# A change to a kernel

A Trainium2 kernel in raw Bass. Each change is traced through the code before it is run; then its result is given, and at the end why.

## The inputs

From the reference program:

~~~python
kernel_name = 'mk_perceiver_d2_seqx_r8_e46d29'
~~~

The reference program's inputs, by name, type and shape:

~~~text
x: float32 [64, 32, 128]
ctx_1024: float32 [64, 257, 128]
mask_Bx1x1xS2_fk0: float32 [64, 1, 1, 257]
mask_BxS2_bk0: bool [64, 257]
L0_xattn_Wq: float32 [128, 128]
L0_xattn_bq: float32 [128]
L0_xattn_Wk: float32 [128, 128]
L0_xattn_bk: float32 [128]
L0_xattn_Wv: float32 [128, 128]
L0_xattn_bv: float32 [128]
L0_xattn_Wo: float32 [128, 128]
L0_xattn_bo: float32 [128]
L0_attn_Wq: float32 [128, 128]
L0_attn_Wk: float32 [128, 64]
L0_attn_Wv: float32 [128, 64]
L0_attn_memory: float32 [64, 64]
L0_attn_memory_norm: float32 [64]
L0_attn_memory_weight: float32 [1]
L0_ffn_router_w: float32 [128, 8]
L0_ffn_router_b: float32 [8]
L0_ffn_w1: float32 [8, 128, 512]
L0_ffn_b1: float32 [8, 512]
L0_ffn_w2: float32 [8, 512, 128]
L0_ffn_b2: float32 [8, 128]
L1_xattn_Wq: float32 [128, 1024]
L1_xattn_Wkv: float32 [128, 2048]
L1_xattn_Wout: float32 [1024, 128]
L1_xattn_bout: float32 [128]
L1_xattn_g_media: float32 [128]
L1_xattn_b_media: float32 [128]
L1_xattn_g_latent: float32 [128]
L1_xattn_b_latent: float32 [128]
L1_attn_dw_w: float32 [128, 1, 4]
L1_attn_dw_b: float32 [128]
L1_attn_pw_w: float32 [128, 128]
L1_attn_pw_b: float32 [128]
L1_attn_ln1_g: float32 [128]
L1_attn_ln1_b: float32 [128]
L1_attn_f_w: float32 [384, 128]
L1_attn_f_b: float32 [384]
L1_attn_dp_w: float32 [128, 192]
L1_attn_ln2_g: float32 [128]
L1_attn_ln2_b: float32 [128]
L1_attn_mlp_w1: float32 [512, 128]
L1_attn_mlp_b1: float32 [512]
L1_attn_mlp_w2: float32 [128, 512]
L1_attn_mlp_b2: float32 [128]
L1_attn_ln3_g: float32 [128]
L1_attn_ln3_b: float32 [128]
L1_ffn_w_gate: float32 [512, 128]
L1_ffn_w_up: float32 [512, 128]
L1_ffn_w_down: float32 [128, 512]
~~~

## The kernel

This version passes the check below. Parts that the changes do not touch are left out, as marked.

~~~python
import concourse.bass as bass
from concourse import mybir
from contextlib import ExitStack
F32 = mybir.dt.float32
I32 = mybir.dt.int32
BF16 = mybir.dt.bfloat16
ALU = mybir.AluOpType
ACT = mybir.ActivationFunctionType
AXX = mybir.AxisListType.X
BATCH, LAT, D, CTX = 64, 32, 128, 257
TOK = BATCH * LAT
HEADS = 16
CHUNK = 512
NCH = TOK // CHUNK
TILES = TOK // 128
EPS = 1e-5
LOWEST = -3.3895313892515355e38
class Core:
    def __init__(self, nc, ctx):
        self.nc, self.ctx = nc, ctx
        self.bank = ctx.enter_context(nc.psum_tensor("bank", [128, 8, CHUNK], F32))
        self.xT = self.sb("xT", [128, TOK])
        self.yT = self.sb("yT", [128, TOK])
        self.ident = self.sb("ident", [128, 128])
# ... lines 25 to 31 left out
    def sb(self, name, shape, dt=F32, ctx=None):
        return (ctx or self.ctx).enter_context(self.nc.sbuf_tensor(name, shape, dt))
    def sem(self, name):
        return self.ctx.enter_context(self.nc.semaphore(name))
# ... lines 36 to 51 left out
        def sb(prefix, shapes, dt=F32):
            return {n: core.sb(f"{prefix}_{n}", shape, dt) for n, shape in shapes.items()}
# ... lines 54 to 121 left out
def layernorm(core, name, src, dst, gamma=None, beta=None, twice=False, room=None, fetch=None):
    nc = core.nc
    mean, var = core.bank[:, 0:4, :], core.bank[:, 4:8, :]
    with ExitStack() as own:
        sq, rstd = room or [core.sb(f"{name}_{n}", [128, TOK], ctx=own) for n in ("sq", "rstd")]
        mean_ready, centred, squared, var_ready, log_ready, rstd_ready, scaled = core.norm_sems
        before = core.norms * NCH
        core.norms += 1
        spent, spent_sems = core.spent, core.spent_sems
        core.spent, core.spent_sems = ExitStack(), []
# ... lines 132 to 161 left out
        def _(act):
            nc.scalar.preload_act_table_set("natural_log_exp_and_others")
            for s in range(NCH + 1):
# ... lines 165 to 167 left out
                if s >= 1:
                    act.wait_ge(var_ready, before + s)
                    nc.scalar.activation(chunk(rstd, s - 1), var[:, s - 1, :], ACT.Ln, bias=(core.eps_twice if twice else core.eps)[:, 0:1],
                                         scale=1.0 + EPS if twice else 1.0).then_inc(log_ready, 1)
                    act.wait_ge(log_ready, before + s)
                    nc.scalar.activation(chunk(rstd, s - 1), chunk(rstd, s - 1), ACT.Exp, scale=-0.5).then_inc(rstd_ready, 1)
def cross_attention_0(core, t):
    nc = core.nc
    DH, GROUPS, RING = D // HEADS, 4, 4
    QUADS = BATCH // RING
    layernorm(core, "ln0", core.xT, core.yT)
    with ExitStack() as own:
        sb = lambda n, s, dt=F32: core.sb(n, s, dt, own)
        sem = core.stage_sem
        w = core.weights
        wq, wk, wv, wo, bias, bv = (w.a[n] for n in ("wq", "wk", "wv", "wo", "bias", "bv"))
        qT, oT = sb("a_qT", [128, TOK]), sb("a_oT", [128, TOK])
        own_head = sb("a_own_head", [128, 4])
        vl, vlast = sb("a_vl", [BATCH, 128]), sb("a_vlast", [128, BATCH, GROUPS, DH])
        ctT, low = sb("a_ctT", [128, RING, CTX]), sb("a_low", [128, RING, CTX])
        kT, qb = sb("a_kT", [128, 2, CTX]), sb("a_qb", [128, 2, 4, LAT])
        v = sb("a_v", [128, 2, 2, 4, GROUPS, DH + 1])
        P, nmax = sb("a_p", [128, 2, GROUPS, CTX]), sb("a_nmax", [128, 2, GROUPS])
        pT = sb("a_pT", [128, 2, 2, GROUPS, 4, LAT])
        edge = sb("a_edge", [128, 2, GROUPS, DH + 1])
        osum, orecip = sb("a_osum", [128, GROUPS, DH + 1]), sb("a_orecip", [128, GROUPS])
        orow = sb("a_orow", [128, BATCH, GROUPS, DH])
        S = [core.bank[:, g, 0:CTX] for g in range(GROUPS)]
        TP = [core.bank[:, 4 + k, :] for k in range(2)]
        KP, VP = core.bank[:, 6, 0:CTX], core.bank[:, 7, 0:256]
        OP = core.bank[:, 7, 256:256 + GROUPS * (DH + 1)].rearrange("p (g d) -> p g d", g=GROUPS)
        q_made, q_copied, head_step, vl_made, vl_copied = (sem(f"a_{n}") for n in ("q_made", "q_copied", "head_step", "vl_made", "vl_copied"))
        vl_stored, vl_loaded, ones_made = sem("a_vl_stored"), sem("a_vl_loaded"), sem("a_ones_made")
        ct_loaded, low_loaded = ([sem(f"a_{n}_loaded{r}") for r in range(RING)] for n in ("ct", "low"))
        qb_made, k_made, k_copied, v_made, v_copied = (sem(f"a_{n}") for n in ("qb_made", "k_made", "k_copied", "v_made", "v_copied"))
        s_made, masked, exp_made, edge_made = (sem(f"a_{n}") for n in ("s_made", "masked", "exp_made", "edge_made"))
        t_made, t_copied, o_made, o_kept = (sem(f"a_{n}") for n in ("t_made", "t_copied", "o_made", "o_kept"))
        inverted, scaled, turned, out_made = (sem(f"a_{n}") for n in ("inverted", "scaled", "turned", "out_made"))
# ... lines 206 to 234 left out
        with nc.Block() as block:
# ... lines 236 to 267 left out
            def _(pool):
                def queries(i, r, first=False):
# ... lines 270 to 275 left out
                def edges(i, r, first):
# ... lines 277 to 280 left out
                    probs = P[:, r % 2, :, CTX - 1:CTX]
# ... lines 282 to 287 left out
                def body(i, first, last):
                    for r in range(RING):
                        edges(i, r, first)
                        if not (last and r >= 2):
                            queries(i, r + 2)
                peeled(pool, QUADS, body)
            @block.tensor
            def _(pe):
                def keys(i, r, first=False):
# ... lines 297 to 301 left out
                def values(i, r, first=False):
                    n = i * RING + r
                    if not first:
                        pe.wait_ge(o_kept, n - 1)
                    for k in range(2):
                        ins = nc.tensor.matmul(VP[:, 128 * k:128 * k + 128], ctT[:, r % RING, 128 * k:128 * k + 128], wv[:], start=True, stop=True)
                    ins.then_inc(v_made, 1)
                def scores(i, r, first=False):
                    n = i * RING + r
                    pe.wait_ge(k_copied, n + 1)
                    pe.wait_ge(qb_made, n + 1)
                    if not first:
                        pe.wait_ge(masked, n * GROUPS)
                    for g in range(GROUPS):
                        rows = slice(32 * g, 32 * g + 32)
                        nc.tensor.matmul(S[g], qb[rows, r % 2].rearrange("p h q -> p (h q)"), kT[rows, r % 2, :], start=True, stop=True).then_inc(s_made, 1)
                def transposes(i, r, first=False):
                    n = i * RING + r
                    pe.wait_ge(exp_made, (n + 1) * GROUPS)
                    if not first:
                        pe.wait_ge(t_copied, n * 2)
                    for k in range(2):
                        for g in range(GROUPS):
                            ins = nc.tensor.transpose(TP[k][:, 128 * g:128 * g + 128], P[:, r % 2, g, 128 * k:128 * k + 128], core.ident[:])
                        ins.then_inc(t_made, 1)
                def output(i, r, last=False):
                    n = i * RING + r
                    pe.wait_ge(t_copied, (n + 1) * 2)
                    pe.wait_ge(v_copied, n + (1 if last else 2))
                    if last:
                        pe.wait_ge(o_kept, n)
                    for g in range(GROUPS):
                        for k in range(2):
                            for h in range(4):
                                ins = nc.tensor.matmul(OP[32 * h:32 * h + 32, g, :], pT[:, r % 2, k, g, h, :], v[:, r % 2, k, h, g, :],
                                                       start=(k == 0), stop=(k == 1))
                    ins.then_inc(o_made, 1)
                def body(i, first, last):
                    for r in range(RING):
                        if not (last and r == RING - 1):
                            scores(i, r + 1)
                        if not (first and r == 0):
                            output(i, r - 1)
                        if not (last and r >= RING - 2):
                            keys(i, r + 2)
                        transposes(i, r, first and r == 0)
                        if not (last and r == RING - 1):
                            values(i, r + 1, first and r == 0)
# ... lines 350 to 356 left out
            def _(act):
                def exponential(i, r, g):
                    n = i * RING + r
                    act.wait_ge(masked, n * GROUPS + (g + 1))
                    nc.scalar.activation(P[:, r % 2, g, :], P[:, r % 2, g, :], ACT.Exp, bias=nmax[:, r % 2, g:g + 1], scale=-1.0).then_inc(exp_made, 1)
                def transposed(i, r, k, first):
                    n = i * RING + r
                    act.wait_ge(t_made, n * 2 + (k + 1))
                    if not (first and r < 2):
                        act.wait_ge(o_made, n - 1)
                    nc.scalar.activation(pT[:, r % 2, k].rearrange("p g h q -> p (g h q)"), TP[k], ACT.Copy).then_inc(t_copied, 1)
                def body(i, first, last):
                    for r in range(RING):
                        ahead = not (last and r == RING - 1)
                        if ahead:
                            for g in range(2):
                                exponential(i, r + 1, g)
                        for k in range(2):
                            transposed(i, r, k, first)
                        if ahead:
                            for g in range(2, GROUPS):
                                exponential(i, r + 1, g)
                for g in range(GROUPS):
                    exponential(0, 0, g)
                peeled(act, QUADS, body)
            @block.vector
            def _(dve):
                def mask(i, r, first=False):
                    n = i * RING + r
                    dve.wait_ge(low_loaded[r % RING], (i + r // RING) * 16 + 16)
                    if not first:
                        dve.wait_ge(t_made, (n - 1) * 2)
                        dve.wait_ge(edge_made, n - 1)
                    for g in range(GROUPS):
                        dve.wait_ge(s_made, n * GROUPS + (g + 1))
                        nc.vector.nop(nofuse=True)
                        nc.vector.tensor_tensor_reduce(P[:, r % 2, g, :], S[g], low[:, r % RING, :], -1.0, 3.4e38, ALU.add, ALU.min,
                                                       accum_out=nmax[:, r % 2, g:g + 1]).then_inc(masked, 1)
                def keys(i, r, first=False):
                    n = i * RING + r
                    dve.wait_ge(k_made, n + 1)
                    if not first:
                        dve.wait_ge(s_made, (n - 1) * GROUPS)
                    nc.vector.tensor_scalar(kT[:, r % 2, :], KP, bias[:, 1:2], None, ALU.add).then_inc(k_copied, 1)
                def values(i, r, first=False):
                    n = i * RING + r
                    dve.wait_ge(v_made, n + 1)
                    if not first:
                        dve.wait_ge(o_made, n - 1)
                    nc.vector.tensor_tensor(v[:, r % 2, :, :, :, 0:DH].rearrange("p k h g d -> p k (h g) d"), VP.rearrange("p (k h d) -> p k h d", k=2, d=DH),
                                            bv[:].rearrange("p (h d) -> p h d", d=DH).unsqueeze(1).broadcast_to([128, 2, HEADS, DH]), ALU.add).then_inc(v_copied, 1)
                def add_edge(i, r, last=False):
                    n = i * RING + r
                    if last:
                        dve.wait_ge(scaled, n)
                    dve.wait_ge(edge_made, n + 1)
                    dve.wait_ge(o_made, n + 1)
                    nc.vector.tensor_tensor(osum[:], OP, edge[:, r % 2], ALU.add).then_inc(o_kept, 1)
                def divide(i, r):
                    n = i * RING + r
                    dve.wait_ge(o_kept, n + 1)
                    nc.vector.reciprocal(orecip[:], osum[:, :, DH]).then_inc(inverted, 1)
                    dve.wait_ge(inverted, n + 1)
                    nc.vector.tensor_tensor(orow[:, bass.ds(n, 1)].rearrange("p a g d -> p (a g) d"), osum[:, :, 0:DH], orecip[:].unsqueeze(2).broadcast_to([128, GROUPS, DH]), ALU.mult).then_inc(scaled, 1)
                def body(i, first, last):
                    for r in range(RING):
                        if not (last and r == RING - 1):
# ... lines 424 to 426 left out
                        if not (last and r >= RING - 2):
                            keys(i, r + 2)
                        if not (first and r == 0):
                            divide(i, r - 1)
                        if not (last and r == RING - 1):
                            values(i, r + 1, first and r == 0)
                keys(0, 0, True)
                keys(0, 1, True)
                dve.wait_ge(ones_made, 1)
                values(0, 0, True)
                mask(0, 0, True)
                peeled(dve, QUADS, body)
                add_edge(QUADS, -1, True)
                divide(QUADS, -1)
        with nc.Block() as block:
            @block.vector
            def _(dve):
                for c in range(NCH):
                    nc.vector.transpose(chunk(oT, c), chunk(orow[:].rearrange("p b g d -> p (b g d)"), c)).then_inc(turned, 1)
                for c in range(NCH):
                    dve.wait_ge(out_made, c + 1)
                    nc.vector.scalar_tensor_tensor(chunk(core.xT, c), core.bank[:, c, :], bias[:, 3:4], chunk(core.xT, c),
                                                   ALU.add, ALU.add)
            @block.tensor
            def _(pe):
                for c in range(NCH):
                    pe.wait_ge(turned, c + 1)
                    nc.tensor.matmul(core.bank[:, c, :], wo[:], chunk(oT, c), start=True, stop=True).then_inc(out_made, 1)
def memory_attention_0(core, t):
    nc = core.nc
    DH, KV = 8, 64
    GROUPS = BATCH // 4
    layernorm(core, "ln1", core.xT, core.yT)
    with ExitStack() as own:
        sb = lambda n, s, dt=F32: core.sb(n, s, dt, own)
        sem = core.sem
        wq, wk, wv, mem, norm_col, gate = (core.weights.b[n] for n in ("wq", "wk", "wv", "mem", "norm_col", "gate"))
        w_loaded = core.weights.b_loaded
        norm = sb("b_norm", [128, 2])
# ... lines 466 to 472 stand in the diff
            @block.gpsimd
            def _(pool):
                step = 0
                def select(m, base, pattern, by):
                    nonlocal step
                    pool.wait_ge(mask_step, step)
                    nc.gpsimd.affine_select(out=m, in_=m, compare_op=ALU.is_ge, fill=0.0, base=base, pattern=pattern,
                                            channel_multiplier=by).then_inc(mask_step, 1)
# ... lines 481 to 487 stand in the diff
                                        pattern=[[-2, TILES], [-1, 2], [0, KV]], channel_multiplier=1).then_inc(mask_step, 1)
                step += 1
                for g in range(4):
# ... lines 491 to 498 stand in the diff
                for n, w in enumerate((wq, wk)):
                    for c in range(NCH):
                        nc.tensor.matmul(core.bank[:, n * NCH + c, :], w[:], chunk(core.yT, c), start=True, stop=True).then_inc(q_made, 1)
            @block.vector
            def _(dve):
                nc.vector.memset(norm[:], 0.0).then_inc(gate_step, 1)
                nc.vector.memset(gate[:, 1:2], 0.0).then_inc(gate_step, 1)
                dve.wait_ge(w_loaded, 128)
                dve.wait_ge(gate_step, 2)
                for r in range(2):
                    rows = slice(KV * r, KV * r + KV)
                    nc.vector.tensor_copy(norm[rows, r:r + 1], norm_col[rows, :])
                for n, dst in enumerate((qT, kT)):
                    for c in range(NCH):
                        dve.wait_ge(q_made, n * NCH + c + 1)
                        nc.vector.tensor_copy(chunk(dst, c), core.bank[:, n * NCH + c, :]).then_inc(q_copied, 1)
# ... lines 515 to 517 left out
                nc.vector.reciprocal(gate[:, 2:3], gate[:, 2:3]).then_inc(gate_step, 1)
                dve.wait_ge(gate_step, 5)
                nc.vector.tensor_scalar(gate[:, 3:4], gate[:, 2:3], -1.0, 1.0, ALU.mult, ALU.add)
            @block.scalar
            def _(act):
                act.wait_ge(w_loaded, 128)
                act.wait_ge(gate_step, 2)
                nc.scalar.activation(gate[:, 1:2], gate[:, 0:1], ACT.Exp, scale=-1.0).then_inc(gate_step, 1)
        with ExitStack() as loop:
            sb = lambda n, s, dt=F32: core.sb(n, s, dt, loop)
# ... lines 528 to 547 stand in the diff
            block = loop.enter_context(nc.Block())
            def due(n, delay):
                c, rest = divmod(n - delay, STEP)
                return c if rest == 0 and 0 <= c < NCH else None
            @block.gpsimd
            def _(pool):
                def body(i, first, last):
                    for j in range(2):
                        n = i * 2 + j
                        if not first:
                            pool.wait_ge(s_made, n - 1)
# ... lines 559 to 612 stand in the diff
                            ins = nc.tensor.matmul(DEN[:, 2 * m:2 * m + 2], high[:, 512 * c + 128 * m:512 * c + 128 * m + 128], norm[:], start=True, stop=True)
                        ins.then_inc(num_made, 1)
                    c = due(n, 3)
# ... lines 616 to 677 stand in the diff
                        nc.scalar.activation(chunk(high, c), chunk(qT, c), ACT.Relu).then_inc(relu_made, 1)
                        act.wait_ge(clipped, c + 1)
                        nc.scalar.activation(chunk(low, c), chunk(low, c), ACT.Exp).then_inc(expd, 1)
                    c = due(n, 3)
                    if c is not None:
                        act.wait_ge(num_made, c + 1)
                        act.wait_ge(elu_made, c + 1)
                        nc.scalar.activation(chunk(low, c), NUM, ACT.Copy).then_inc(num_kept, 1)
                    c = due(n, 4)
                    if c is not None:
                        act.wait_ge(turned, c + 1)
# ... lines 689 to 741 stand in the diff
                        nc.vector.tensor_scalar(chunk(low, c), chunk(qT, c), 0.0, None, ALU.min).then_inc(clipped, 1)
                    c = due(n, 1)
                    if c is not None:
                        dve.wait_ge(relu_made, c + 1)
                        dve.wait_ge(expd, c + 1)
                        nc.vector.scalar_tensor_tensor(chunk(high, c), chunk(low, c), -1.0, chunk(high, c), ALU.add, ALU.add).then_inc(elu_made, 1)
                    c = due(n, 3)
                    if c is not None:
                        dve.wait_ge(num_made, c + 1)
# ... lines 751 to 757 stand in the diff
                        nc.vector.tensor_tensor(chunk(low, c), chunk(low, c), SPREAD, ALU.mult).then_inc(weighed, 1)
# ... lines 759 to 785 stand in the diff
    def __init__(self, core, own):
        sb = lambda n, s, dt=F32: core.sb(n, s, dt, own)
        self.keyT = sb("x_keyT", [128, BATCH, CTX + LAT])
        self.affine = sb("x_affine", [128, 5])
        self.media, self.blank = sb("x_media", [128, 2, 128]), sb("x_blank", [128, 128])
        self.blank_made, self.blank_stored = core.sem("x_blank_made"), core.sem("x_blank_stored")
        self.wqk, self.wvo = sb("x_wqk", [128, HEADS, 128]), sb("x_wvo", [128, HEADS, 128])
        self.mask8, self.low = sb("x_mask8", [BATCH, CTX + LAT], mybir.dt.uint8), sb("x_low", [BATCH, CTX + LAT])
        self.low_dram = core.nc.dram_tensor("mask1_low", (BATCH, CTX + LAT), F32, kind="Internal").ap()
# ... lines 795 to 803 left out
def experts_0(core, t, cx):
    nc = core.nc
    E, HID, KCH, CHOICES = 8, 512, 4, 2
# ... lines 807 to 812 left out
    HEAD = 64
    BIG, BELOW_HALF = 1.5 * 2.0 ** 23, -255.0 / 512
    with ExitStack() as own:
        sb = lambda n, s, dt=F32: core.sb(n, s, dt, own)
# ... lines 817 to 833 left out
        taken = 44 * (CTX + LAT)
# ... lines 835 to 847 left out
        best, top, pick = (scratch(TILES) for _ in range(3))
        chosen, weighed = scratch(CHOICES * TILES, E), scratch(CHOICES * TILES, E)
        whole, parts128, ones, before = (scratch(128) for _ in range(4))
# ... lines 851 to 857 left out
        assert taken <= BATCH * (CTX + LAT)
        at_row = core.yT[:].bitcast(BF16).rearrange("p (n r) -> p n r", r=128)
        wide = lambda v: v.unsqueeze(2).broadcast_to([128, TILES, E])
# ... lines 861 to 872 left out
        def fetch(sp):
# ... lines 874 to 877 left out
            sp.dma_start(cx.media[:].rearrange("p n d -> p (n d)"), t["L1_xattn_media"].broadcast_to([128, 256])).then_inc(affine_loaded, 16)
# ... lines 879 to 881 left out
        sem = core.stage_sem
# ... lines 883 to 888 left out
        top_made, exp_made, gates_made, diagonals = (sem(f"c_{n}") for n in ("top_made", "exp_made", "gates_made", "diagonals"))
# ... lines 890 to 893 left out
        measured, summed, logged, rooted, centred, turned, kept = (
# ... lines 895 to 897 left out
        UP, Y, XT, TC = ([core.bank[:, 2 * n + r, :] for r in range(2)] for n in range(4))
# ... lines 899 to 975 left out
        def _(pe):
# ... lines 977 to 1045 left out
            for s in range(SLOTS + 1):
                if s % 4 == 0 and s < SLOTS:
                    _, values = nc.values_load_multi_w_load_instructions(weight_at[0:1, s:s + 4], engines=(mybir.EngineType.PE,), min_val=0, max_val=(E - 1) * WIDTH)
# ... lines 1049 to 1067 left out
        def _(act):
            def keep_product(n):
                dst, scale = ((cx.wqk, HEAD ** -0.5), (cx.wvo, 1.0))[n]
# ... lines 1071 to 1094 left out
            def keep_keys(u):
                act.wait_ge(turned, u + 1)
                if u == LAST:
                    keys, src = cx.keyT[:, :, CTX + LAT - 1], TC[u % 2][:, 0:BATCH]
                else:
                    keys = cx.keyT[:, 4 * (u // 2):4 * (u // 2) + 4, 128 * (u % 2):128 * (u % 2) + 128].rearrange("p b (r k) -> p b r k", r=4)
# ... lines 1101 to 1123 left out
        def _(dve):
# ... lines 1125 to 1151 left out
            def normalise(u):
                rows, tiles = rows_of(u)
                at = slot_of(u)
                dve.wait_ge(rooted, u + 1)
                for m in range(tiles):
                    ins = v.tensor_scalar(ct[0:rows, at, m, :], ct[0:rows, at, m, :], moments[0:rows, at, m, 0:1], rstd[0:rows, at, m:m + 1],
                                          ALU.subtract, ALU.mult)
                ins.then_inc(centred, 1)
# ... lines 1160 to 1223 left out
            def load_places(s):
                _, values = nc.values_load_multi_w_load_instructions(weight_at[0:1, s:s + 4], engines=(mybir.EngineType.DVE,), min_val=0, max_val=(E - 1) * WIDTH)
# ... lines 1226 to 1251 left out
def cross_attention_1(core, t, cx):
    nc = core.nc
    KEYS, BLOCKS = CTX + LAT, 10
    GROUPS = 4
# ... lines 1256 to 1259 left out
        sb = lambda n, s, dt=F32: core.sb(n, s, dt, own)
        sem = core.stage_sem
# ... lines 1262 to 1267 left out
        P, pT = sb("d_p", [128, 2, GROUPS, BLOCKS * 32]), sb("d_pT", [128, 2, GROUPS, BLOCKS * 32])
        nmax, total, rtotal = (sb(f"d_{n}", [128, 2, GROUPS]) for n in ("nmax", "total", "rtotal"))
        a, latent_part = sb("d_a", [128, 2, HEADS, 4, LAT]), sb("d_latent_part", [128, 4, 128])
        S = [core.bank[:, n, 0:KEYS] for n in (0, 1)]
# ... lines 1272 to 1275 left out
        lat_turned, lat_kept, lat_stored = (sem(f"d_lat_{n}") for n in ("turned", "kept", "stored"))
        padded, latents_placed = sem("d_padded"), sem("d_latents_placed")
        q_made, q_copied = sem("d_q_made"), sem("d_q_copied")
        s_made, max_made, exp_made, recip, normed, turned = (sem(f"d_{n}") for n in ("s_made", "max_made", "exp_made", "recip", "normed", "turned"))
        o_made, o_copied, out_made, out_added = (sem(f"d_{n}") for n in ("o_made", "o_copied", "out_made", "out_added"))
# ... lines 1281 to 1318 left out
                def normalise(i, u):
                    b, g = divmod(u, GROUPS)
                    pool.wait_ge(recip, i * UNITS + (u + 1))
                    p = P[:, b % 2, g, 0:KEYS]
                    nc.gpsimd.tensor_tensor(p, p, rtotal[:, b % 2, g:g + 1].broadcast_to([128, KEYS]), ALU.mult).then_inc(normed, 1)
                nc.gpsimd.tensor_copy(keyT[:, :, CTX - 1:EDGE], latT[:].rearrange("p (b q) -> p b q", b=BATCH)).then_inc(latents_placed, 1)
                nc.gpsimd.memset(P[:, :, :, KEYS:BLOCKS * 32], 0.0).then_inc(padded, 1)
                def body(i, first, last):
                    for u in range(UNITS):
                        normalise(i, u)
# ... lines 1329 to 1341 left out
                def scores(i, b, g, first):
                    u = b * GROUPS + g
                    if g == 0 and b % 4 == 0:
                        pe.wait_ge(q_copied, (i * 2 + b // 4) * 4 + 4)
                    if not (first and u < 2):
                        pe.wait_ge(max_made, i * UNITS + (u - 1))
                    nc.tensor.matmul(S[u % 2], q[:, b // 4, b % 4, 4 * g:4 * g + 4, :].rearrange("p h q -> p (h q)"),
                                     keyT[:, bass.ds(i * EIGHT + b, 1), :].rearrange("p a k -> p (a k)"), start=True, stop=True).then_inc(s_made, 1)
# ... lines 1350 to 1407 left out
                def exponential(i, u):
                    b, g = divmod(u, GROUPS)
                    act.wait_ge(max_made, i * UNITS + (u + 1))
                    p = P[:, b % 2, g, 0:KEYS]
                    nc.scalar.activation(p, p, ACT.Exp, bias=nmax[:, b % 2, g:g + 1], scale=-1.0,
                                         accum_out=total[:, b % 2, g:g + 1]).then_inc(exp_made, 1)
# ... lines 1414 to 1419 left out
                def body(i, first, last):
                    for b in range(EIGHT):
                        for g in range(GROUPS):
                            exponential(i, b * GROUPS + g)
                        if not (last and b >= 4):
                            queries(i, b)
                        if not (first and b == 0):
                            latent_means(i, b - 1)
# ... lines 1428 to 1443 left out
                def invert(i, u):
                    b, g = divmod(u, GROUPS)
                    dve.wait_ge(exp_made, i * UNITS + (u + 1))
                    nc.vector.reciprocal(rtotal[:, b % 2, g:g + 1], total[:, b % 2, g:g + 1]).then_inc(recip, 1)
# ... lines 1448 to 1501 left out
    core.spent, core.spent_sems = ExitStack(), []
    with ExitStack() as own:
        own.enter_context(spent)
        sb = lambda n, s, dt=F32: core.sb(n, s, dt, own)
        sem = core.sem
        cols, fb, pw, fw, dpa, dpb, w1, w2 = (core.weights.e[n] for n in ("cols", "fb", "pw", "fw", "dpa", "dpb", "w1", "w2"))
        fneg, fhalf, eps_twice = sb("e_fneg", [128, 4]), sb("e_fhalf", [128, 4]), sb("e_eps_twice", [128, 1])
        hT, taps, conv_bias = sb("e_hT", [128, TOK]), sb("e_taps", [128, K, 128]), sb("e_conv_bias", [128, 1])
        sq, rstd, both = sb("e_sq", [128, TOK]), sb("e_rstd", [128, TOK]), sb("e_both", [128, TOK])
        kept, new, cand, seq = (sb(f"e_{n}", [128, 2, 3, CHUNK]) for n in ("kept", "new", "cand", "seq"))
        mid = sb("e_mid", [128, 2, KCH, CHUNK])
        xT, yT = core.xT, core.yT
# ... lines 1514 to 1523 left out
        up_made, act_made, down_made, summed, finished = (sem(f"e_{n}") for n in ("up_made", "act_made", "down_made", "summed", "finished"))
# ... lines 1525 to 1833 left out
def quantised_ffn_1(core, t, z):
# ... lines 1835 to 1839 left out
    with ExitStack() as own:
        sb = lambda n, s, dt=F32: core.sb(n, s, dt, own)
        sem = core.sem
# ... lines 1843 to 1848 left out
        most, mult, sd = (sb(f"f_{n}", [128, TILES]) for n in ("most", "mult", "sd"))
        Y, X = [core.bank[:, n, :] for n in range(4)], [core.bank[:, n, :] for n in range(4, 8)]
# ... lines 1851 to 1854 left out
        gu_made, silu_made, h_made, most_made, pair_step, mult_made, rounded, clipped, t_made, t_copied, d_made, finished = (
            sem(f"f_{n}") for n in ("gu_made", "silu_made", "h_made", "most_made", "pair_step", "mult_made", "rounded", "clipped", "t_made", "t_copied", "d_made", "finished"))
# ... lines 1857 to 2021 left out
        core = Core(nc, ctx)
        core.weights = Weights(core)
# ... lines 2024 to 2069 left out
    cols = [a[f"L1_attn_{n}"] for n in ("ln1_g", "ln1_b", "ln2_g", "ln2_b", "ln3_g", "ln3_b", "pw_b", "mlp_b2", "dw_b")]
# ... lines 2071 to 2094 left out
~~~

## The check

Each version is built for the chip and then run in the instruction-level simulator with its race detector on. The run must end, and the outputs must be finite and agree with the reference within bounds. A version can fail by a data race, a semaphore race, a deadlock, NaN or inf, wrong values, a read of memory that it has not written, or a refusal by the build. The simulator fills memory that was never written with NaN and refuses most reads of bytes that still belong to an earlier tile.

## Change 1, to the kernel above

~~~diff
--- before.py
+++ after.py
@@ -466,7 +466,7 @@
         place = sb("b_place", [2 * TILES, TILES, 2, KV])
         qT, kT, aT = sb("b_qT", [128, TOK]), sb("b_kT", [128, TOK]), sb("b_aT", [128, TOK])
         own_head = sb("b_own_head", [128, 4])
-        key_scale = sb("b_key_scale", [128, 4])
+        query_scale = sb("b_query_scale", [128, 4])
         gate_step, mask_step = sem("b_gate_step"), sem("b_mask_step")
         q_made, q_copied = sem("b_q_made"), sem("b_q_copied")
         with nc.Block() as block:
@@ -481,7 +481,7 @@
                     step += 1
                 nc.gpsimd.memset(own_head[:], 1.0).then_inc(mask_step, 1)
                 nc.gpsimd.memset(place[:], 0.0).then_inc(mask_step, 1)
-                nc.gpsimd.memset(key_scale[:], DH ** -0.5).then_inc(mask_step, 1)
+                nc.gpsimd.memset(query_scale[:], DH ** -0.5).then_inc(mask_step, 1)
                 step = 3
                 pool.wait_ge(mask_step, step)
                 nc.gpsimd.affine_select(out=place[:], in_=place[:], compare_op=ALU.not_equal, fill=1.0, base=0,
@@ -491,8 +491,8 @@
                     rows = own_head[32 * g:32 * g + 32, :]
                     select(rows, 0, [[-DH, 4]], 1)
                     select(rows, DH - 1, [[DH, 4]], -1)
-                select(key_scale[:], 0, [[-32, 4]], 1)
-                select(key_scale[:], 31, [[32, 4]], -1)
+                select(query_scale[:], 0, [[-32, 4]], 1)
+                select(query_scale[:], 31, [[32, 4]], -1)
             @block.tensor
             def _(pe):
                 pe.wait_ge(w_loaded, 128)
@@ -528,20 +528,21 @@
             qb = sb("b_qb", [128, 2, 4, 4, LAT])
             kb = sb("b_kb", [128, 2, 4, 4, LAT])
             yg = sb("b_yg", [128, 2, 4, 4, LAT])
-            vb = sb("b_vb", [128, 2, 4, 128])
+            v = sb("b_v", [128, 2, 4, 4, DH + 1])
             p = sb("b_p", [128, 2, 4, 4, LAT])
             pT = sb("b_pT", [128, 2, 4, 128])
-            top, total, rtotal = (sb(f"b_{n}", [128, 2, 16]) for n in ("top", "total", "rtotal"))
-            odiag = sb("b_odiag", [128, 2, 4, 4, LAT])
-            S = [core.bank[:, n, :].rearrange("p (c k) -> p c k", k=LAT) for n in (0, 1)]
-            TP, OP, VP = (core.bank[:, n, :].rearrange("p (b k) -> p b k", b=4) for n in (2, 3, 4))
-            qb_made, yg_made, vb_cleared, v_made, v_copied, s_made = (sem(f"b_{n}") for n in ("qb_made", "yg_made", "vb_cleared", "v_made", "v_copied", "s_made"))
-            top_made, shifted, exp_made, summed, recip, normed = (sem(f"b_{n}") for n in ("top_made", "shifted", "exp_made", "summed", "recip", "normed"))
-            t_made, t_copied, o_made, o_masked, o_copied = (sem(f"b_{n}") for n in ("t_made", "t_copied", "o_made", "o_masked", "o_copied"))
+            top, rtotal = sb("b_top", [128, 2, 16]), sb("b_rtotal", [128, 16])
+            orow = sb("b_orow", [128, 16, DH])
+            S = core.bank[:, 0, :].rearrange("p (c k) -> p c k", k=LAT)
+            TP, VP = (core.bank[:, n, :].rearrange("p (b k) -> p b k", b=4) for n in (2, 4))
+            OP = core.bank[:, 1::2, 0:4 * (DH + 1)].rearrange("p h (b d) -> p b h d", b=4)
+            qb_made, yg_made, ones_made, v_made, v_copied, s_made = (sem(f"b_{n}") for n in ("qb_made", "yg_made", "ones_made", "v_made", "v_copied", "s_made"))
+            top_made, shifted, exp_made = (sem(f"b_{n}") for n in ("top_made", "shifted", "exp_made"))
+            t_made, t_copied, o_made, o_inverted, o_scaled, o_turned = (sem(f"b_{n}") for n in ("t_made", "t_copied", "o_made", "o_inverted", "o_scaled", "o_turned"))
             low, high = sb("b_low", [128, TOK]), sb("b_high", [128, TOK])
             inverse, inverse_t = sb("b_inverse", [128, 8]), sb("b_inverse_t", [8, 128])
-            NUM, SPREAD = core.bank[:, 5, :], core.bank[:, 7, :]
-            DEN, TURNED = core.bank[:, 6, 0:8], core.bank[0:8, 6, 128:256]
+            NUM, SPREAD = core.bank[:, 6, :], core.bank[:, 6, :]
+            DEN, TURNED = core.bank[:, 1, 256:264], core.bank[0:8, 3, 256:384]
             clipped, relu_made, expd, elu_made, num_made, num_kept, inverted, turned, turned_kept, spread, weighed, chain = (
                 sem(f"b_{n}") for n in ("clipped", "relu_made", "expd", "elu_made", "num_made", "num_kept", "inverted", "turned", "turned_kept", "spread", "weighed", "chain"))
             STEP = 3
@@ -559,54 +560,53 @@
                         toks = bass.ds(n * 128, 128)
                         queries, keys = (m[:, toks].rearrange("p (b q) -> p b q", b=4) for m in (qT, kT))
                         for g in range(4):
-                            nc.gpsimd.tensor_tensor(kb[:, j, :, g, :], keys, key_scale[:, g:g + 1].unsqueeze(2).broadcast_to([128, 4, LAT]), ALU.mult)
-                            ins = nc.gpsimd.tensor_tensor(qb[:, j, :, g, :], queries, own_head[:, g:g + 1].unsqueeze(2).broadcast_to([128, 4, LAT]), ALU.mult)
+                            nc.gpsimd.tensor_tensor(kb[:, j, :, g, :], keys, own_head[:, g:g + 1].unsqueeze(2).broadcast_to([128, 4, LAT]), ALU.mult)
+                            ins = nc.gpsimd.tensor_tensor(qb[:, j, :, g, :], queries, query_scale[:, g:g + 1].unsqueeze(2).broadcast_to([128, 4, LAT]), ALU.mult)
                         ins.then_inc(qb_made, 1)
-                nc.gpsimd.memset(vb[:], 0.0).then_inc(vb_cleared, 1)
+                nc.gpsimd.memset(v[:], 1.0).then_inc(ones_made, 1)
                 unrolled(GROUPS // 2, body)
             @block.tensor
             def _(pe):
-                def transposes(i, j, first=False):
-                    n = i * 2 + j
-                    pe.wait_ge(normed, n + 1)
-                    if not first:
+                def transposes(n):
+                    pe.wait_ge(exp_made, n + 1)
+                    if n >= 1:
                         pe.wait_ge(t_copied, n)
                     for b in range(4):
-                        ins = nc.tensor.transpose(TP[:, b, :], p[:, j % 2, b].rearrange("p c k -> p (c k)"), core.ident[:])
+                        ins = nc.tensor.transpose(TP[:, b, :], p[:, n % 2, b].rearrange("p c k -> p (c k)"), core.ident[:])
                     ins.then_inc(t_made, 1)
-                def scores(i, j, first):
-                    n = i * 2 + j
+                def scores(n):
+                    j = n % 2
                     pe.wait_ge(qb_made, n + 1)
-                    if not first:
-                        pe.wait_ge(shifted, n - 1)
+                    if n >= 1:
+                        pe.wait_ge(shifted, n)
                     for b in range(4):
-                        ins = nc.tensor.matmul(S[j].rearrange("p (b g) k -> p b (g k)", b=4)[:, b, :], qb[:, j, b].rearrange("p h q -> p (h q)"),
-                                               kb[:, j, b].rearrange("p g k -> p (g k)"), start=True, stop=True)
+                        ins = nc.tensor.matmul(S.rearrange("p (b h) k -> p b (h k)", b=4)[:, b, :], qb[:, j, b].rearrange("p g q -> p (g q)"),
+                                               kb[:, j, b].rearrange("p h k -> p (h k)"), start=True, stop=True)
                     ins.then_inc(s_made, 1)
-                def output(i, j, first=False):
-                    n = i * 2 + j
+                def output(n):
                     pe.wait_ge(t_copied, n + 1)
                     pe.wait_ge(v_copied, n + 1)
-                    if not first:
-                        pe.wait_ge(o_masked, n)
+                    if n >= 1:
+                        pe.wait_ge(o_scaled, n)
                     for b in range(4):
-                        ins = nc.tensor.matmul(OP[:, b, :], vb[:, j % 2, b, :], pT[:, j % 2, b, :], start=True, stop=True)
+                        for g in range(4):
+                            for h in range(4):
+                                rows, cols = slice(32 * h, 32 * h + 32), slice(32 * g, 32 * g + 32)
+                                ins = nc.tensor.matmul(OP[cols, b, h, :], pT[rows, n % 2, b, cols], v[rows, n % 2, b, g, :], start=True, stop=True)
                     ins.then_inc(o_made, 1)
-                def values(i, j, first):
-                    n = i * 2 + j
-                    if not (first and j == 0):
+                def values(n):
+                    if n >= 1:
                         pe.wait_ge(v_copied, n)
                     pe.wait_ge(yg_made, n + 1)
                     for b in range(4):
-                        ins = nc.tensor.matmul(VP[:, b, :], yg[:, j, b].rearrange("p r q -> p (r q)"), wv[:], start=True, stop=True)
+                        ins = nc.tensor.matmul(VP[:, b, :], yg[:, n % 2, b].rearrange("p r q -> p (r q)"), wv[:], start=True, stop=True)
                     ins.then_inc(v_made, 1)
-                    retrieve(n)
                 def retrieve(n):
                     c = due(n, 2)
                     if c is not None:
                         pe.wait_ge(elu_made, c + 1)
                         if c:
-                            pe.wait_ge(num_kept, c)
+                            pe.wait_ge(weighed, c)
                             pe.wait_ge(turned_kept, c)
                         nc.tensor.matmul(NUM, mem[:], chunk(high, c), start=True, stop=True)
                         for m in range(4):
@@ -616,62 +616,42 @@
                     if c is not None:
                         pe.wait_ge(inverted, c + 1)
                         nc.tensor.transpose(TURNED, inverse[:], core.ident[:]).then_inc(turned, 1)
-                    c = due(n, 5)
+                    c = due(n, 4)
                     if c is not None:
                         pe.wait_ge(turned_kept, c + 1)
-                        if c:
-                            pe.wait_ge(weighed, c)
+                        pe.wait_ge(num_kept, c + 1)
                         for m in range(4):
                             ins = nc.tensor.matmul(SPREAD[:, 128 * m:128 * m + 128], place[0:8, m].rearrange("r s d -> r (s d)"), inverse_t[:], start=True, stop=True)
                         ins.then_inc(spread, 1)
-                def body(i, first, last):
-                    for j in range(2):
-                        if not first:
-                            transposes(i, j - 2)
-                        scores(i, j, first)
-                        if not first:
-                            output(i, j - 2)
-                        values(i, j, first)
-                body(0, True, False)
-                transposes(1, -2, True)
-                scores(1, 0, False)
-                output(1, -2, True)
-                values(1, 0, False)
-                transposes(1, -1)
-                scores(1, 1, False)
-                output(1, -1)
-                values(1, 1, False)
-                for i in range(2, GROUPS // 2):
-                    body(i, False, False)
-                for j in (-2, -1):
-                    transposes(GROUPS // 2, j)
-                    output(GROUPS // 2, j)
+                for n in range(GROUPS):
+                    if n >= 1:
+                        transposes(n - 1)
+                    scores(n)
+                    if n >= 1:
+                        output(n - 1)
+                    values(n)
+                    retrieve(n)
+                transposes(GROUPS - 1)
+                output(GROUPS - 1)
             @block.scalar
             def _(act):
-                def transposed(i, j):
-                    act.wait_ge(t_made, i * 2 + j + 1)
-                    nc.scalar.activation(pT[:, j % 2], TP, ACT.Copy).then_inc(t_copied, 1)
-                def masked(i, j, first=False):
-                    act.wait_ge(o_made, i * 2 + j + 1)
-                    if not first:
-                        act.wait_ge(o_copied, i * 2 + j - 1)
+                def transposed(n):
+                    act.wait_ge(t_made, n + 1)
+                    nc.scalar.activation(pT[:, n % 2], TP, ACT.Copy).then_inc(t_copied, 1)
+                def exponential(n):
+                    act.wait_ge(shifted, n + 1)
+                    nc.scalar.activation(p[:, n % 2], p[:, n % 2], ACT.Exp).then_inc(exp_made, 1)
+                def values(n):
+                    act.wait_ge(v_made, n + 1)
                     for h in range(4):
-                        ins = nc.scalar.activation(odiag[:, j % 2, :, h, :], OP[:, :, 32 * h:32 * h + 32], ACT.Copy, scale=own_head[:, h:h + 1])
-                    ins.then_inc(o_masked, 1)
-                def exponential(i, j):
-                    act.wait_ge(shifted, i * 2 + j + 1)
-                    nc.scalar.activation(p[:, j], p[:, j], ACT.Exp).then_inc(exp_made, 1)
-                def values(i, j):
-                    act.wait_ge(v_made, i * 2 + j + 1)
-                    for g in range(4):
-                        rows = slice(32 * g, 32 * g + 32)
-                        ins = nc.scalar.activation(vb[rows, j, :, rows], VP[rows, :, rows], ACT.Copy)
+                        rows = slice(32 * h, 32 * h + 32)
+                        ins = nc.scalar.activation(v[rows, n % 2, :, :, 0:DH], VP[rows].rearrange("p b (g h d) -> p b g h d", g=4, h=4)[:, :, :, h, :], ACT.Copy)
                     ins.then_inc(v_copied, 1)
-                def tokens(i, j, first=False):
-                    if not first:
-                        act.wait_ge(v_made, i * 2 + j - 1)
-                    feats = core.yT[:, bass.ds((i * 2 + j) * 128, 128)].rearrange("p (b q) -> p b q", b=4)
-                    nc.scalar.activation(yg[:, j], feats.unsqueeze(2).broadcast_to([128, 4, 4, LAT]), ACT.Copy).then_inc(yg_made, 1)
+                def tokens(n):
+                    if n >= 2:
+                        act.wait_ge(v_made, n - 1)
+                    feats = core.yT[:, 128 * n:128 * n + 128].rearrange("p (b q) -> p b q", b=4)
+                    nc.scalar.activation(yg[:, n % 2], feats.unsqueeze(2).broadcast_to([128, 4, 4, LAT]), ACT.Copy).then_inc(yg_made, 1)
                 def retrieve(n):
                     c = due(n, 0)
                     if c is not None:
@@ -689,53 +669,34 @@
                         if c:
                             act.wait_ge(spread, c)
                         nc.scalar.activation(inverse_t[:], TURNED, ACT.Copy).then_inc(turned_kept, 1)
-                act.wait_ge(vb_cleared, 1)
-                for j in range(2):
-                    tokens(0, j, True)
-                    exponential(0, j)
-                    values(0, j)
-                    retrieve(j)
-                for j in range(2):
-                    tokens(1, j)
-                    transposed(1, j - 2)
-                    exponential(1, j)
-                    masked(1, j - 2, True)
-                    values(1, j)
-                    retrieve(2 + j)
-                for i in range(2, GROUPS // 2):
-                    for j in range(2):
-                        tokens(i, j)
-                        transposed(i, j - 2)
-                        exponential(i, j)
-                        masked(i, j - 2)
-                        values(i, j)
-                        retrieve(i * 2 + j)
-                for j in (-2, -1):
-                    transposed(GROUPS // 2, j)
-                    masked(GROUPS // 2, j)
+                act.wait_ge(ones_made, 1)
+                for n in range(GROUPS + 1):
+                    if n >= 1:
+                        values(n - 1)
+                        transposed(n - 1)
+                    if n < GROUPS:
+                        retrieve(n)
+                        tokens(n)
+                        exponential(n)
             @block.vector
             def _(dve):
-                def shift(i, j):
-                    n = i * 2 + j
+                def shift(n):
+                    j = n % 2
                     dve.wait_ge(s_made, n + 1)
-                    nc.vector.tensor_reduce(top[:, j], S[j], AXX, ALU.max).then_inc(top_made, 1)
+                    nc.vector.tensor_reduce(top[:, j], S, AXX, ALU.max).then_inc(top_made, 1)
                     dve.wait_ge(top_made, n + 1)
-                    nc.vector.tensor_tensor(p[:, j].rearrange("p b c k -> p (b c) k"), S[j], top[:, j].unsqueeze(2).broadcast_to([128, 16, LAT]),
+                    nc.vector.tensor_tensor(p[:, j].rearrange("p b c k -> p (b c) k"), S, top[:, j].unsqueeze(2).broadcast_to([128, 16, LAT]),
                                             ALU.subtract).then_inc(shifted, 1)
-                def normalise(i, j):
-                    n, jj = i * 2 + j, j % 2
-                    probs = p[:, jj].rearrange("p b c k -> p (b c) k")
-                    dve.wait_ge(exp_made, n + 1)
-                    nc.vector.tensor_reduce(total[:, jj], probs, AXX, ALU.add).then_inc(summed, 1)
-                    dve.wait_ge(summed, n + 1)
-                    nc.vector.reciprocal(rtotal[:, jj], total[:, jj]).then_inc(recip, 1)
-                    dve.wait_ge(recip, n + 1)
-                    nc.vector.tensor_tensor(probs, probs, rtotal[:, jj].unsqueeze(2).broadcast_to([128, 16, LAT]), ALU.mult).then_inc(normed, 1)
-                def output(i, j):
-                    n = i * 2 + j
-                    dve.wait_ge(o_masked, n + 1)
-                    nc.vector.tensor_reduce(aT[:, bass.ds(n * 128, 128)].rearrange("p (b q) -> p b q", b=4),
-                                            odiag[:, j % 2].rearrange("p b h q -> p b q h"), AXX, ALU.add).then_inc(o_copied, 1)
+                def output(n):
+                    dve.wait_ge(o_made, n + 1)
+                    nc.vector.reciprocal(rtotal[:].rearrange("p (b h) -> p b h", b=4), OP[:, :, :, DH]).then_inc(o_inverted, 1)
+                    dve.wait_ge(o_inverted, n + 1)
+                    if n >= 1:
+                        dve.wait_ge(o_turned, n)
+                    nc.vector.tensor_tensor(orow[:].rearrange("p (b h) d -> p b h d", b=4), OP[:, :, :, 0:DH],
+                                            rtotal[:].rearrange("p (b h) -> p b h", b=4).unsqueeze(3).broadcast_to([128, 4, 4, DH]), ALU.mult).then_inc(o_scaled, 1)
+                    dve.wait_ge(o_scaled, n + 1)
+                    nc.vector.transpose(aT[:, 128 * n:128 * n + 128], orow[:].rearrange("p c d -> p (c d)")).then_inc(o_turned, 1)
                 def retrieve(n):
                     c = due(n, 0)
                     if c is not None:
@@ -751,7 +712,7 @@
                         if c:
                             dve.wait_ge(turned, c)
                         nc.vector.reciprocal(inverse[:], DEN).then_inc(inverted, 1)
-                    c = due(n, 6)
+                    c = due(n, 5)
                     if c is not None:
                         dve.wait_ge(num_kept, c + 1)
                         dve.wait_ge(spread, c + 1)
@@ -759,27 +720,17 @@
                         dve.wait_ge(weighed, c + 1)
                         nc.vector.scalar_tensor_tensor(chunk(core.xT, c), chunk(low, c), gate[:, 2:3], chunk(core.xT, c), ALU.mult, ALU.add).then_inc(chain, 1)
                 def attended(c):
-                    dve.wait_ge(o_copied, 4 * c + 4)
+                    dve.wait_ge(o_turned, 4 * c + 4)
                     dve.wait_ge(chain, c + 1)
                     nc.vector.scalar_tensor_tensor(chunk(core.xT, c), chunk(aT, c), gate[:, 3:4], chunk(core.xT, c), ALU.mult, ALU.add)
-                def body(i, outputs):
-                    for j in range(2):
-                        if not (isinstance(i, int) and i == j == 0):
-                            normalise(i, j - 1)
-                        shift(i, j)
-                        if j >= 2 - outputs:
-                            output(i, j - 3)
-                        retrieve(i * 2 + j)
-                        if (i * 2 + j) % 4 == 3 and i * 2 + j >= 7:
-                            attended((i * 2 + j - 7) // 4)
-                body(0, 0)
-                body(1, 1)
-                for i in range(2, GROUPS // 2):
-                    body(i, 2)
-                normalise(GROUPS // 2, -1)
-                output(GROUPS // 2, -3)
-                output(GROUPS // 2, -2)
-                output(GROUPS // 2, -1)
+                for n in range(GROUPS):
+                    shift(n)
+                    if n >= 1:
+                        output(n - 1)
+                    retrieve(n)
+                    if n % 4 == 3 and n >= 7:
+                        attended((n - 7) // 4)
+                output(GROUPS - 1)
                 attended(NCH - 1)
 class Context:
     RING = 6
~~~

### Trace

1. The hunks in order.
 - `key_scale` becomes `query_scale`, same shape [128, 4]; the memset and both `select` calls follow.
 - Buffers: `vb` becomes `v` [128, 2, 4, 4, 9]; `odiag`, `total` leave; `orow` enters. PSUM: S in bank 0, TP bank 2, VP bank 4, OP in banks 1, 3, 5, 7 columns 0:36, NUM and SPREAD both in bank 6, DEN in bank 1 columns 256:264, TURNED in bank 3 partitions 0:8 columns 256:384.
 - Pool: the masks on keys and queries swap; `v` is memset to 1.0.
 - PE: flat loop; `output` becomes 64 tiled matmuls; NUM waits on `weighed`; SPREAD moves from delay 5 to 4 and gains `num_kept`.
 - ACT: `masked` goes; `values` copies per h; flat loop.
 - DVE: `normalise` goes; `output` is reciprocal, multiply, transpose; delay 6 becomes 5; `attended` waits `o_turned`.

2. Is the algebra kept? `qb[..., g, q]` keeps features 32g to 32g+31 scaled, and `kb[..., h, k]` keeps sub-head h, so S row (g q), column (h k) holds head 4g+h. TP turns it to rows (h k), columns (g q). `v[rows h, b, g, 0:DH]` takes VP columns (g, h, d). The matmul with `pT[rows, n % 2, b, cols]` gives OP[(g q), b, h, d], and column 8 is the sum through the ones. The DVE transpose acts on 32x32 blocks: orow[32g+q, 32b+8h+d] goes to aT[32g+8h+d, 32b+q], the feature layout that `chunk(aT, c)` needs. Values agree.

3. Are the ones and the key buffers written before use? Pool sets `v` to 1.0 and ACT does `act.wait_ge(ones_made, 1)` before any copy; PE reaches `v` through `v_copied`. `own_head` and `query_scale` are finished in the earlier Block. Nothing unwritten is read.

4. Tile legality: output matmuls have K=32 at partition 32h and M=32 at partition 32g. The Trainium skill says that different row tiles may not write one PSUM bank at the same time. Row tile h always writes bank 2h+1 (`1::2`), so four row tiles use four banks. Every group is one start/stop matmul, so cleared bits lose no sum.

5. Ring reuse. `shift(n)` writes p[n%2], last read by transposes(n-2) in PE iteration n-1, ahead of scores(n); `s_made` n+1 covers it. `transposed(n)` writes pT[n%2]; `t_made` n+1 follows output(n-2) on PE, whose matmuls complete in program order. `values(n)` on ACT is covered likewise by `v_made` n+1. `rtotal` is rewritten only after DVE waited on `o_scaled`; `orow` after `o_turned`. Single S: `pe.wait_ge(shifted, n)`. TP: `t_copied` n. VP: `v_copied` n. These hold.

6. Does it hang? Due steps are n=3c+delay, at most 14, inside 16. PE iteration 5: transposes(4) needs exp_made 5 (ACT iteration 4), scores(5) needs shifted 5 (DVE iteration 4), output(4) needs t_copied 5 (ACT iteration 5, whose values and transposed come first), values(5) needs yg_made 6. NUM for c=1 needs `weighed` 1, from DVE retrieve(5), which needs spread 1 (PE retrieve(4)) and num_kept 1 (ACT retrieve(3)). ACT retrieve(6) needs clipped 3 from DVE iteration 6, which needs PE output(5), already released by ACT's transposed(5). The tail, PE transposes(15) then output(15), is met by ACT n=16. No cycle.

7. Bank 6: NUM is written at 3c+2, read by ACT (`num_kept`), then SPREAD at 3c+4 waits `num_kept` c+1; the next NUM waits `weighed`. Every pair there is ordered.

8. Bank 1: what orders DEN against OP of head 0? DEN's DVE read at iteration 3c+3 follows DVE output(3c+2), which waited `o_made`; the next OP write, output(3c+3), follows PE's `inverted` wait. That side is ordered. The DEN write is different. At PE n=2 the order is output(1), values(2), retrieve(2), with waits v_copied 2, yg_made 3 and elu_made 1. `elu_made` 1 comes from DVE iteration 1, while DVE output(1) runs in iteration 2. So PE's write of DEN into bank 1 has no edge after DVE's reads of OP bank 1. Addresses are disjoint, the bank and all quadrants are shared. Timing may hide this one, as NUM and values run in between.

9. Bank 3: TURNED's write at PE retrieve(3) waits `inverted` 1, which follows DVE output(2); ordered. Its read: ACT iteration 4 runs values(3), transposed(3), then retrieve(4), delay 4, c=0: `act.wait_ge(turned, c + 1)` then the copy of TURNED from bank 3, partitions 0:8. PE iteration 4 runs output(3) before retrieve(4). output(3) waits t_copied 4, v_copied 4 and o_scaled 3. The first two are raised by ACT just before the TURNED copy, the last by DVE iteration 3. None is `turned_kept`; PE waits for `turned_kept` 1 first in retrieve(4), after output(3).

10. Does this overlap really occur? t_copied 4 releases output(3) exactly as ACT proceeds to the TURNED copy, 128 columns. The second output matmul, h=1, g=0, writes bank 3, partitions 0 to 31, the same quadrant. `turned` 1 was raised an iteration earlier and does not delay ACT. The two are concurrent on essentially every schedule, again at n=7, 10, 13. The Trainium skill states that two engines on one bank and quadrant collide even at disjoint columns, reads included. Before the change OP had bank 3 to itself and DEN with TURNED bank 6, so neither pairing existed.

11. The columns do not overlap, so bytes alone would show nothing; the fault rests on bank-level conflict, which the check counts among races. The surrounding code orders by bank too: in `cross_attention_0`, `values` waits `o_kept` merely because VP and OP share bank 7.

12. Ranking: the TURNED read against output(3) in bank 3 is near certain in time; DEN against DVE output(1) in bank 1 is unordered earlier at n=2. Both are the same class. Values, slots and semaphore counts otherwise agree. The forecast is a race by PSUM bank conflict.

Verdict before the run: it fails with a data race (chance of passing: 27 in 100).

### Result

The version failed with a data race.

~~~text
PsumBankConflict: PSUM bank conflict (core 0): DVE READ(bank) and the earlier PE WRITE(bank) both use PSUM bank 1, partitions 0-31, and nothing orders them: the earlier instruction is PE instruction #3206 and engine DVE is only synchronized with PE instructions through #3197.
Prior Instruction I-2506 :  PE Matmult out=[dt.float32@bank_set+774:[[4096, 128], [1, 2]]] in=[dt.float32@b_norm_set:[[2, 128], [1, 2]], dt.float32@b_high_set+384:[[2048, 128], [1, 128]]] start_tensor_calc=True stop_tensor_calc=True tile_size=(128, 128) tile_position=(0, 0)  update:S[b_num_made]++1
Current Instruction I-3978 : DVE Reciprocal wait:S[b_o_made]>=2 out=[dt.float32@b_rtotal_set:[[16, 128], [1, 16]]] in=[dt.float32@bank_set+520:[[4096, 128], [9, 4], [1024, 4]]]  update:S[b_o_inverted]++1
~~~

## Trying a fix

Step 8 found this: bank 1 holds `DEN`, PE #3206 at +774, against DVE's reciprocal on `b_o_made` >= 2, synchronized through #3197. PE must wait for `o_scaled`. Steps 9 and 10 give the bank 3 twin: `output` at due step 3 must wait for `turned_kept`.

~~~diff
--- before.py
+++ after.py
@@ -589,4 +589,7 @@
                     if n >= 1:
                         pe.wait_ge(o_scaled, n)
+                    c = due(n, 3)
+                    if c is not None:
+                        pe.wait_ge(turned_kept, c + 1)
                     for b in range(4):
                         for g in range(4):
@@ -609,4 +612,5 @@
                             pe.wait_ge(weighed, c)
                             pe.wait_ge(turned_kept, c)
+                        pe.wait_ge(o_scaled, n)
                         nc.tensor.matmul(NUM, mem[:], chunk(high, c), start=True, stop=True)
                         for m in range(4):
~~~

At retrieve(n), `o_scaled` n means DVE has finished both reads of OP from output(n-1), and those need only PE work already issued. For output(3c+3), ACT's TURNED copy needs `turned` c+1, `t_made` 3c+4 and `spread` c, all issued earlier, so neither wait closes a cycle. Left risks are another bank pairing in the left-out lines, a fault in values that the race hid, or PE writes of differing tiles in one bank. Chance of passing: 80 in 100.

The patched version passed the check.

The run confirms that the patched version passes; it was not run on a chip. The fault is cured by real order: DEN follows both DVE reads of OP, and output matmuls follow ACT's TURNED copy. The overlap of those pairs is given up. The first wait also holds NUM, in bank 6, which does not need it. No run tested the `turned_kept` wait alone; by the printed waits, nothing else orders `output(3)` after ACT's TURNED copy.

## Why change 1 failed

The deciding rule comes from the Trainium skill's PSUM page: two engines on one bank and quadrant collide even at disjoint columns, reads included. Before the change OP had bank 3 to itself and DEN bank 6, so no order between them was needed. A chip can raise the error and read wrong data if the two accesses overlap; that overlap was not run.

The trace in hindsight. The forecast was right. Step 8 decided it: "PE's write of DEN into bank 1 has no edge after DVE's reads of OP bank 1". The result shows that the checker needs only a missing order, so the doubt "Timing may hide this one" did not matter to it. Step 12 ranked the TURNED read against `output(3)` in bank 3 as the nearer in time, but that pair appears in no message, and its overlap on a chip was not run, so "near certain in time" and step 10's "on essentially every schedule" are unsupported; only the missing order follows from the code. The patched version orders both pairs and leaves every tile in its bank. No step that carried the finding rested on left-out lines.

To carry over. When a change packs a small PSUM tile into spare columns of a bank that another tile uses, check that any two accesses by different engines to the same bank and quadrant, reads and writes alike, are ordered by a wait or a chain of waits, even where their columns differ.
